# A change to a kernel

A Trainium2 kernel in Tile. Each change is traced through the code before it is run; then its result is given, and at the end why.

## The inputs

The reference program's inputs, by name, type and shape:

~~~text
x: float32 [2708, 128]
adj: float32 [2708, 2708]
L0_gnn_W: float32 [128, 128]
L0_gnn_b: float32 [128]
L1_gnn_Wq: float32 [1024, 128]
L1_gnn_Wk: float32 [1024, 128]
L1_gnn_Wv: float32 [1024, 128]
L1_gnn_Wo: float32 [128, 1024]
L2_gnn_W_n: float32 [128, 128]
L2_gnn_b_n: float32 [128]
L2_gnn_W_c: float32 [128, 128]
L2_gnn_b_c: float32 [128]
L2_gnn_gamma: float32 [128]
L2_gnn_beta: float32 [128]
L3_gnn_weight: float32 [128, 128]
L3_gnn_bias: float32 [128]
L3_gnn_w1: float32 [128, 256]
L3_gnn_b1: float32 [128]
~~~

## The kernel

This version passes the check below. Parts that the changes do not touch are left out, as marked.

~~~python
# ... lines 1 to 4 stand in the diff
from concourse.masks import make_identity
from concourse._compat import with_exitstack
FP = mybir.dt.float32
AF = mybir.ActivationFunctionType
ALU = mybir.AluOpType
AX = mybir.AxisListType
PSUM = bass.MemoryType.PSUM
DRAM = bass.MemoryType.DRAM
P = 128
BK = 512
HEAD = 8
GRP = 4
SLOT = 32
KS = 16
ROOM = (16, 9, 8, 7, 7, 7, 6, 6, 6, 5, 5, 5, 5, 4, 4, 4, 4, 3, 3, 3, 2, 2)
# ... lines 20 to 26 left out
C1, C2, C3, C4, C5 = (
    c * ALPHA**n
    for n, c in enumerate((2.6071958561, 3.3987033779, 2.9538204677, 1.9332496968, 1.0), 1)
# ... lines 30 to 56 left out
):
    nc = tc.nc
    N, C = x.shape
# ... lines 60 to 63 left out
    NG = C // GRP
    rows = _cuts(N, P)
    NT = len(rows)
    NF = N // P
    REM = N - NF * P
# ... lines 69 to 73 left out
    const = ctx.enter_context(tc.tile_pool(name="const", bufs=1))
    keep = ctx.enter_context(tc.tile_pool(name="keep", bufs=1))
    dram = ctx.enter_context(tc.tile_pool(name="dram", bufs=1, space=DRAM))
    ident = const.tile([P, P], FP, name="ident")
    make_identity(nc, ident)
    ones = const.tile([P, P], FP, name="ones")
    nc.gpsimd.memset(ones, 1.0)
# ... lines 81 to 90 left out
    for t, (r0, _) in enumerate(rows):
# ... lines 92 to 96 left out
    list_d = dram.tile([N, REC], I32, name="list_d")
# ... lines 98 to 102 left out
    def neighbours(t, sz, a):
# ... lines 104 to 113 left out
        nc.scalar.activation(
            a[:sz], a[:sz], AF.Relu, scale=-1.0, accum_out=below[:sz, t : t + 1]
        )
        yield
    def load_rows(eng, dst, src):
        if NF:
            eng.dma_start(dst[:, :NF], src[: NF * P].rearrange("(t p) c -> p t c", p=P))
        if REM:
            eng.dma_start(dst[:REM, NF], src[NF * P :])
    def store_rows(eng, dst, src):
        if NF:
            eng.dma_start(dst[: NF * P].rearrange("(t p) c -> p t c", p=P), src[:, :NF])
        if REM:
            eng.dma_start(dst[NF * P :], src[:REM, NF])
    load_rows(nc.sync, x_sb, x)
# ... lines 129 to 151 left out
    def norm_relu(pool, ps, name):
# ... lines 153 to 156 left out
        for t, (_, sz) in enumerate(rows):
# ... lines 158 to 163 left out
        for t, (_, sz) in enumerate(rows):
            nc.vector.tensor_scalar(
                h[:sz, t], x_sb[:sz, t], mv[:sz, t, 0:1], rstd[:sz, t : t + 1],
                ALU.subtract, ALU.mult,
            )
            nc.scalar.activation(h[:sz, t], h[:sz, t], AF.Relu)
        for t0, tw in _cuts(NT, 4):
            pt = ps.tile([P, BK], FP, name="ln_ps", tag="tr")
            s0 = rows[t0][0]
            w = rows[t0 + tw - 1][0] + rows[t0 + tw - 1][1] - s0
            for t in range(tw):
                sz = rows[t0 + t][1]
                nc.tensor.transpose(
                    pt[:, t * P : t * P + sz], h[:sz, t0 + t], ident[:sz, :sz]
                )
            nc.vector.tensor_copy(hT[:, s0 : s0 + w], pt[:, :w])
        return h, hT
    with ExitStack() as ph:
        lp = ph.enter_context(tc.tile_pool(name="l0", bufs=1))
# ... lines 183 to 185 left out
        ps = ph.enter_context(tc.tile_pool(name="l0_ps", bufs=3, space=PSUM))
# ... lines 187 to 196 left out
        def turned(t, a, both):
            sz = rows[t][1]
            at = tp.tile([P, NT, P], FP, name="a_tr")
            for m0, mw in _cuts(NT, 4):
                pt = ps.tile([P, 4, P], FP, name="a_ps", tag="tr")
                whole = sum(rows[m0 + m][1] == P for m in range(mw))
                for m in range(mw):
                    c0, cw = rows[m0 + m]
                    nc.tensor.transpose(pt[:cw, m, :sz], a[:sz, c0 : c0 + cw], ident[:sz, :sz])
                if whole:
                    if both and (m0 // 4) % 2:
                        nc.vector.tensor_copy(at[:, m0 : m0 + whole, :sz], pt[:, :whole, :sz])
                    else:
                        nc.scalar.copy(at[:, m0 : m0 + whole, :sz], pt[:, :whole, :sz])
                if whole < mw:
                    nc.scalar.copy(at[:REM, NF, :sz], pt[:REM, whole, :sz])
# ... lines 213 to 218 left out
        with tc.manual_schedule():
            nat = [rows_of_adj(t) for t in range(2)]
            for t, (_, sz) in enumerate(rows):
# ... lines 222 to 226 left out
            nc.vector.reciprocal(rstd, rstd)
            for t0, tw in _cuts(NT, 4):
                pt = ps.tile([P, BK], FP, name="ln_ps", tag="tr")
                s0 = rows[t0][0]
                w = rows[t0 + tw - 1][0] + rows[t0 + tw - 1][1] - s0
                for t in range(t0, t0 + tw):
                    sz = rows[t][1]
                    h = hp.tile([P, C], FP, name="h_0", bufs=6)
                    nc.vector.tensor_scalar(
                        h[:sz], x_sb[:sz, t], mv[:sz, t, 0:1], rstd[:sz, t : t + 1],
                        ALU.subtract, ALU.mult,
                    )
                    nc.scalar.activation(h[:sz], h[:sz], AF.Relu)
                    o = (t - t0) * P
                    nc.tensor.transpose(pt[:, o : o + sz], h[:sz], ident[:sz, :sz])
                nc.scalar.copy(hT[:, s0 : s0 + w], pt[:, :w])
            for t, (r0, sz) in enumerate(rows):
                pf = pm.tile([P, C], FP, name="fc_ps", tag="mm")
                nc.tensor.matmul(pf[:sz], hT[:, r0 : r0 + sz], w0_sb, start=True, stop=False)
                nc.tensor.matmul(pf[:sz], ones[0:1, :sz], b0_sb, start=False, stop=True)
                nc.scalar.copy(fc[:sz, t], pf[:sz])
# ... lines 248 to 251 left out
            def products(n):
                for _ in range(min(n, len(ready))):
                    t, m = ready.pop(0)
# ... lines 255 to 264 left out
            for t, (r0, sz) in enumerate(rows):
                if t + 2 < NT:
                    nat.append(rows_of_adj(t + 2))
                a = nat[t]
                nc.vector.reduce_sum(deg[:sz, t : t + 1], a[:sz], axis=AX.X)
# ... lines 270 to 272 left out
                nc.vector.reciprocal(d, d)
# ... lines 274 to 281 left out
            for t in range(STAY):
                nc.vector.scalar_tensor_tensor(
                    x_sb[:, t], sums0[t // 4][:, t % 4], dinv[:, t : t + 1], x_sb[:, t],
                    ALU.mult, ALU.add,
                )
            def product(t):
                sz = rows[t][1]
                at = there.pop(t)
                po = pm.tile([P, C], FP, name="l0_o", tag="mm")
                for m, (_, mz) in enumerate(rows):
# ... lines 292 to 294 left out
                nc.vector.scalar_tensor_tensor(
                    x_sb[:sz, t], po[:sz], dinv[:sz, t : t + 1], x_sb[:sz, t],
                    ALU.mult, ALU.add,
                )
            for t in range(STAY, NT):
                if t + 2 < NT:
                    nat.append(rows_of_adj(t + 2))
                there[t] = turned(t, nat[t - STAY], True)
                if t > STAY:
                    product(t - 1)
            product(NT - 1)
    VW = HEAD + 1
    QKV = 3 * HEAD + 1
    q_at, k_at, v_at = (slice(i * HEAD, (i + 1) * HEAD) for i in range(3))
    qkv_c = dram.tile([P, N + 1, QKV], FP, name="qkv_c")
# ... lines 310 to 316 stand in the diff
        if sh + n <= P:
            return [(0, n, sh, r)]
        return [(0, P - sh, sh, r), (P - sh, n, 0, r + 1)]
    def from_heads(eng, dst, src, d, t0, nt, n=P):
        for p0, p1, c, r in runs(d, t0, n):
            eng.dma_start(dst[p0:p1], src[c : c + p1 - p0, r : r + nt])
    def to_heads(eng, dst, src, d, t0, nt, n=P):
        for p0, p1, c, r in runs(d, t0, n):
            eng.dma_start(dst[c : c + p1 - p0, r : r + nt], src[p0:p1])
    top = keep.tile([P, 4], FP, name="top")
    most2 = keep.tile([P, 2, C], FP, name="most2")
    x1_d = dram.tile([N, C], FP, name="x1_d")
    store_rows(nc.sync, x1_d, x_sb)
    with ExitStack() as ph:
        lp = ph.enter_context(tc.tile_pool(name="l1p", bufs=1))
        wk_pool = ph.enter_context(tc.tile_pool(name="l1w", bufs=2))
        op = ph.enter_context(tc.tile_pool(name="l1o", bufs=2))
        ps = ph.enter_context(tc.tile_pool(name="l1p_ps", bufs=2, space=PSUM))
        pm = ph.enter_context(tc.tile_pool(name="l1p_pm", bufs=6, space=PSUM))
        def by_head(src, name):
# ... lines 337 to 339 left out
            for i0, iw in _cuts(KC, 4):
# ... lines 341 to 343 left out
                c0, cw = i0 * P // HEAD, iw * P // HEAD
                nc.vector.tensor_copy(
                    dst[:, :, c0 : c0 + cw],
# ... lines 347 to 349 left out
        wT = [
            by_head(w, f"wT{i}")
            for i, w in enumerate((wq, wk, wv))
        ]
        _, hT = norm_relu(lp, ps, "1")
# ... lines 355 to 357 left out
        for c0, cw in cols:
            ot = op.tile([P, BK, QKV], FP, name="qkv")
            nc.gpsimd.memset(ot[:, :, 3 * HEAD :], 1.0)
            for i in range(3):
                for e in range(HEAD):
                    pq = pm.tile([P, BK], FP, name="qkv_ps", tag="mm")
                    nc.tensor.matmul(
                        pq[:, :cw], wT[i][:, e], hT[:, c0 : c0 + cw], start=True, stop=True
                    )
                    scale = (C**-0.5, 1.0, 1.0)[i]
                    to = ot[:, :cw, i * HEAD + e]
                    if e % 2:
                        nc.scalar.mul(to, pq[:, :cw], scale)
                    else:
                        nc.vector.tensor_scalar_mul(to, pq[:, :cw], scale)
            nc.sync.dma_start(qkv_c[:, c0 : c0 + cw], ot[:, :cw])
    def load_wo(lp, wk_pool, ps, tag):
# ... lines 375 to 377 left out
        woT = lp.tile([P, HEAD, C], FP, name="woT")
        for k0, kw in _cuts(HEAD, 4):
            pt = ps.tile([P, 4, C], FP, name="wo_ps", tag="tr")
            for k in range(kw):
                nc.tensor.transpose(pt[:, k], wo_h[:, k0 + k], ident)
            nc.vector.tensor_copy(woT[:, k0 : k0 + kw], pt[:, :kw])
        return woT
    def project_out(op, ps, woT, t):
        r0, sz = rows[t]
# ... lines 387 to 393 stand in the diff
                nc.tensor.matmul(
                    po[:sz], o[:, :sz, k], woT[:, k], start=k == k0, stop=k == k0 + kw - 1
# ... lines 396 to 402 stand in the diff
        big = ph.enter_context(tc.tile_pool(name="l1_big", bufs=3))
        tm = ph.enter_context(tc.tile_pool(name="l1_tm", bufs=2))
        sm = ph.enter_context(tc.tile_pool(name="l1_sm", bufs=2))
        fp = ph.enter_context(tc.tile_pool(name="l1_f", bufs=2))
        yp = ph.enter_context(tc.tile_pool(name="l1_y", bufs=2))
        ftp = ph.enter_context(tc.tile_pool(name="l1_ft", bufs=8))
        ps_t = ph.enter_context(tc.tile_pool(name="l1_pst", bufs=2, space=PSUM))
        ps_m = ph.enter_context(tc.tile_pool(name="l1_psm", bufs=1, space=PSUM))
        ps_g = ph.enter_context(tc.tile_pool(name="l1_psg", bufs=2, space=PSUM))
        ps_q = ph.enter_context(tc.tile_pool(name="l1_psq", bufs=1, space=PSUM))
        cw = lp.tile([P, NT, KS], FP, name="c_w")
        B_W = 29
        def features(mul, k, b, f, kp=None):
            n, T = k.shape[:2]
            kp = k if kp is None else kp
# ... lines 418 to 422 left out
            nc.scalar.copy(b[:, :, 1:9], k)
            nc.scalar.copy(f[:, :, :8], k)
# ... lines 425 to 430 left out
            for a in range(2):
                mul(
                    crs[:, :, :, 2 * a : 2 * a + 2],
                    kh[:, :, :, 2:4],
                    ks[:, :, :, a : a + 1].to_broadcast([n, T, 2, 2]),
                )
            o = 8
            for h in range(2):
                mul(
                    f[:, :, o : o + 16].rearrange("p t (a b) -> p t a b", a=4),
                    kh[:, :, h, :, None].to_broadcast([n, T, 4, 4]),
                    inn[:, :, h, None, :4].to_broadcast([n, T, 4, 4]),
# ... lines 443 to 445 left out
            for a in range(2):
                mul(
                    three[:, :, :, a],
                    kh[:, :, :, 2 - 2 * a : 4 - 2 * a],
                    inn[:, :, :, 4 + a : 5 + a].to_broadcast([n, T, 2, 2]),
                )
            o += 8
            for src, w in ((inn, 6), (crs, 4)):
                for h in range(2):
                    mul(
                        f[:, :, o : o + 4 * w].rearrange("p t (a b) -> p t a b", a=w),
                        src[:, :, h, :, None].to_broadcast([n, T, w, 4]),
                        kh[:, :, 1 - h, None, :].to_broadcast([n, T, w, 4]),
# ... lines 459 to 461 left out
        def weights():
            W = lp.tile([P, B_ALL], FP, name="W")
            two = sm.tile([P, 1, HEAD], FP, name="w_k")
            nc.vector.tensor_scalar_add(
                two.rearrange("p o (c w) -> p (o c) w", w=2),
                ident[:, :4, None].to_broadcast([P, 4, 2]),
                1.0,
            )
            b = sm.tile([P, 1, B_W], FP, name="w_b")
            f = sm.tile([P, 1, F_ALL], FP, name="w_f")
            nc.vector.memset(b, 1.0)
            features(lambda o, x, y: nc.vector.tensor_tensor(o, x, y, ALU.mult), two, b, f)
            pt = ps_t.tile([P, BK], FP, name="w_t", tag="tr")
            nc.tensor.transpose(pt[:, :4], f[:4, 0], ident[:4, :4])
            y = sm.tile([P, 4], FP, name="w_y")
            nc.vector.tensor_copy(y, pt[:, :4])
            a = sm.tile([P, 4], FP, name="w_a")
            u = sm.tile([P, 4], FP, name="w_u")
            nc.vector.tensor_scalar(a, y, 1.5, None, ALU.is_gt)
            for low in (3.0, 6.0):
                nc.vector.tensor_scalar(u, y, low, None, ALU.is_gt)
                nc.vector.tensor_tensor(a, a, u, ALU.add)
            nc.vector.tensor_tensor(u, a, a, ALU.mult)
            nc.vector.tensor_tensor(u, u, a, ALU.subtract)
            d = sm.tile([P, 1], FP, name="w_d")
            nc.vector.reduce_sum(d, u, axis=AX.X)
            nc.vector.tensor_scalar(u, a, 4.0, 2.0, ALU.mult, ALU.add)
            nc.vector.tensor_tensor(u, u, d.to_broadcast([P, 4]), ALU.add)
            nc.vector.reciprocal(u, u)
            nc.vector.tensor_scalar_mul(u, u, 20.0 * C5)
            for h in range(2):
                o = 9 + 6 * h
                nc.vector.tensor_copy(
                    W[:, o : o + 4].rearrange("p (c w) -> p c w", w=2),
                    u[:, 2 * h : 2 * h + 2, None].to_broadcast([P, 2, 2]),
# ... lines 497 to 500 left out
            r = sm.tile([1, F_ALL], FP, name="w_r")
# ... lines 502 to 510 left out
            pt = ps_t.tile([P, BK], FP, name="w_t", tag="tr")
            nc.tensor.matmul(pt[:, :1], r, ones[0:1, 0:1], start=True, stop=True)
            m = sm.tile([P, 1], FP, name="w_m")
            nc.vector.tensor_copy(m, pt[:, :1])
            nc.vector.tensor_scalar_mul(W, W, m)
            nc.vector.memset(W[:8, 0:1], C1)
            nc.vector.memset(W[:8, 1:9], C2)
            nc.vector.memset(W[:8, 9:], 0.0)
            return W
        def prepare(g, got):
# ... lines 521 to 527 stand in the diff
                nc.gpsimd.tensor_tensor(sq, raw[:, :, :, at], raw[:, :, :, at], ALU.mult)
                yield
                n2 = sm.tile([P, GRP, NT], FP, name="n2")
                nc.vector.reduce_sum(n2, sq, axis=AX.X)
                nc.vector.tensor_reduce(
                    most2[:, e, g * GRP : (g + 1) * GRP], n2, axis=AX.X, op=ALU.max
# ... lines 534 to 550 stand in the diff
            yield
        def sums(g, ro):
            vs = got[g][1]
# ... lines 554 to 564 stand in the diff
                from_heads(nc.sync, raw[:, i], qkv_c, g * GRP + i, 0, NT)
            yield "loaded"
            kv = lp.tile([P, NT, GRP, 2, HEAD], FP, name="n_kv", tag="n_kv")
            qn = lp.tile([P, NT, GRP, HEAD], FP, name="n_q")
            for dst, src in (
                (kv[:, :, :, 0], k_at),
                (kv[:, :, :, 1], v_at),
                (qn, q_at),
            ):
# ... lines 574 to 576 left out
            hs = slice(g * GRP, (g + 1) * GRP)
            store_rows(
                nc.sync,
                kv_n[:, hs].rearrange("n i k -> n (i k)"),
                kv.rearrange("p t i e k -> p t (i e k)"),
            )
            store_rows(
                nc.sync, q_n[:, hs].rearrange("n i k -> n (i k)"), qn.rearrange("p t i k -> p t (i k)")
            )
            yield
        def search(t):
# ... lines 588 to 590 left out
            yield "loaded"
            yield from neighbours(t, sz, a)
        def ahead(gens):
            gens = list(gens)
            next(gens[0])
            yield
            for a, b in zip(gens, gens[1:] + [None]):
                for n, _ in enumerate(a):
                    yield
                    if n == 0 and b is not None:
                        next(b)
                        yield
        def in_order():
            B = KS + 1
            cnt = sm.tile([P, NT], FP, name="s_cnt")
            on = lp.tile([P, NT, KS], FP, name="s_on", tag="r_on")
            nc.vector.tensor_scalar(on, nval, 0.0, None, ALU.is_gt)
            nc.vector.reduce_sum(cnt, on, axis=AX.X)
            ki = tm.tile([P, B, NT], I32, name="s_ki", tag="tmp")
            nc.gpsimd.iota(ki, pattern=[[-1, B], [0, NT]], base=KS, channel_multiplier=0)
            ui = tm.tile([P, P], I32, name="s_ui", tag="c_q")
            nc.gpsimd.iota(ui, pattern=[[1, P]], base=0, channel_multiplier=-1)
            yield
            up = tm.tile([P, P], FP, name="s_up", tag="c_q")
            nc.vector.tensor_copy(up, ui)
            nc.vector.tensor_scalar(up, up, 0.0, None, ALU.is_gt)
            is_in = tm.tile([P, B, NT], FP, name="s_in", tag="tmp")
            nc.vector.tensor_copy(is_in, ki)
            nc.vector.tensor_tensor(
                is_in, is_in, cnt[:, None].to_broadcast([P, B, NT]), ALU.is_equal
# ... lines 621 to 623 left out
            W = B * NT
            pt = ps_t.tile([P, BK], FP, name="s_tot", tag="tr")
            nc.tensor.matmul(pt[:, :W], ones, flat_in, start=True, stop=True)
            acc = [big.tile([P, W], FP, name=f"s_acc{i}", tag="big") for i in range(2)]
            nc.vector.memset(acc[0][:, :1], 0.0)
            nc.vector.tensor_copy(acc[0][:, 1:], pt[:, : W - 1])
            pt = ps_t.tile([P, BK], FP, name="s_pre", tag="tr")
# ... lines 631 to 634 left out
            a, b = acc
            w = 1
            while w < W:
                nc.vector.tensor_copy(b[:, :w], a[:, :w])
                nc.vector.tensor_tensor(b[:, w:], a[:, w:], a[:, : W - w], ALU.add)
# ... lines 640 to 642 left out
            nc.vector.tensor_tensor(a, a, pre, ALU.add)
            nc.vector.tensor_tensor(a, a, flat_in, ALU.mult)
            place = sm.tile([P, NT], FP, name="s_place")
            nc.vector.reduce_sum(
                place, a.rearrange("p (b t) -> p t b", t=NT), axis=AX.X
            )
            at = sm.tile([P, NT], I32, name="s_at")
            nc.vector.tensor_copy(at, place)
            yield
            for t, (_, sz) in enumerate(rows):
                nc.gpsimd.indirect_dma_start(
                    out=list_d,
                    out_offset=bass.IndirectOffsetOnAxis(ap=at[:sz, t : t + 1], axis=0),
# ... lines 656 to 660 left out
            load_rows(nc.sync, srt, list_d)
            for _ in range(4):
# ... lines 663 to 665 left out
            for t, room in enumerate(ROOM):
# ... lines 667 to 669 left out
            nc.vector.tensor_reduce(
                full, over.rearrange("p t k -> p (t k)"), axis=AX.X, op=ALU.max
            )
            yield
        S = 2
        def from_neighbours():
            nc.scalar.activation(cw, s_val, AF.Exp, scale=2.0)
            yield
            yield
            nc.vector.tensor_scalar_add(cw, cw, -1.0)
            todo = [(t, s0, w) for t in range(NT) for s0, w in _cuts(ROOM[t], S)]
            qs, kvs, cs, accs = {}, {}, {}, {}
            done = []
            def load(b):
                t, s0, w = todo[b]
                r0, sz = rows[t]
                if s0 == 0:
                    qs[t] = tm.tile([P, C, HEAD], FP, name="c_q", tag="c_q")
                    nc.gpsimd.indirect_dma_start(
# ... lines 689 to 691 left out
                        in_offset=bass.IndirectOffsetOnAxis(ap=s_row[:sz, t], axis=0),
                    )
                kvs[b] = big.tile([P, S, C, 2, HEAD], FP, name="c_kv", tag="big")
                for e in range(w):
                    nc.gpsimd.indirect_dma_start(
# ... lines 697 to 699 left out
                        in_offset=bass.IndirectOffsetOnAxis(
                            ap=s_nbr[:sz, t, s0 + e : s0 + e + 1], axis=0
                        ),
                    )
            def logits(b):
                t, s0, w = todo[b]
                sz = rows[t][1]
                cs[b] = sm.tile([P, S, C], FP, name="c_c")
                for e in range(w):
                    z = tm.tile([P, C, HEAD], FP, name="c_z", tag="tmp")
                    nc.vector.tensor_tensor(
                        z[:sz], kvs[b][:sz, e, :, 0], qs[t][:sz], ALU.mult
                    )
# ... lines 713 to 753 stand in the diff
                while done:
                    t = done.pop()
                    sz = rows[t][1]
                    nc.gpsimd.indirect_dma_start(
                        out=more_n.rearrange("n c k -> n (c k)"),
                        out_offset=bass.IndirectOffsetOnAxis(ap=s_row[:sz, t], axis=0),
                        in_=accs.pop(t)[:sz].rearrange("p c k -> p (c k)"),
# ... lines 761 to 766 stand in the diff
                    load(b + 1)
                    yield
                if b < len(todo):
                    yield from logits(b)
                store()
# ... lines 772 to 818 stand in the diff
            while gens:
                for gen in list(gens):
                    try:
                        next(gen)
                        yield
                    except StopIteration:
                        gens.remove(gen)
# ... lines 826 to 851 stand in the diff
        bqs = [lp.tile([P, NT, B_W], FP, name=f"bq{i}") for i in range(2)]
        for b in bks + bqs:
            nc.gpsimd.memset(b, 1.0)
        def mul_v(o, x, y):
            nc.vector.tensor_tensor(o, x, y, ALU.mult)
        def mul_g(o, x, y):
            nc.gpsimd.tensor_tensor(o, x, y, ALU.mult)
        got = []
        fks, ys, fqs, fts, pms, mws, ros = {}, {}, {}, {}, {}, {}, {}
        def keys(d, h):
            t0, t1 = parts[h]
            T = t1 - t0
            raw = got[d // GRP][0][:, d % GRP, t0:t1]
# ... lines 865 to 867 left out
            y = ys[d, h] = yp.tile([P, TM, VW, B_ALL], FP, name="y")
            mul_g(
                y[:, :T],
                b[:, :T, None, :B_ALL].to_broadcast([P, T, VW, B_ALL]),
                raw[:, :, 2 * HEAD :, None].to_broadcast([P, T, VW, B_ALL]),
            )
        def queries(d):
# ... lines 875 to 878 left out
            nc.scalar.copy(kp, k)
            features(mul_v, k, bqs[d % 2], fqs[d], kp)
        def moments(d, h, n0, n1):
            if d not in pms:
                pms[d] = ps_m.tile([P, BK], FP, name="m_ps")
            for t in range(*parts[h])[n0:n1]:
                sz, m = rows[t][1], t - parts[h][0]
                nc.tensor.matmul(
                    pms[d][:, : B_ALL * VW],
# ... lines 888 to 892 left out
        def weighted(d):
            mws[d] = sm.tile([P, VW, B_ALL], FP, name="mw")
            nc.vector.tensor_tensor(
                mws[d],
                pms.pop(d)[:, : B_ALL * VW].rearrange("p (k b) -> p k b", k=VW),
                W[:, None].to_broadcast([P, VW, B_ALL]),
                ALU.mult,
            )
        chunks = [(h, a, min(4, b - a)) for h, (b0, b1) in enumerate(parts)
                  for a, b in [(x, b1) for x in range(b0, b1, 4)]]
        NCH = len(chunks)
        def turn(d, c):
            h, t0, n = chunks[c]
            pt = ps_t.tile([P, 4, P], FP, name="f_ps", tag="tr")
            for m in range(n):
                nc.tensor.transpose(pt[:, m], fqs[d][:, t0 + m], ident)
            fts[d, c] = ftp.tile([P, 4, P], FP, name="fT")
            nc.scalar.copy(fts[d, c][:, :n], pt[:, :n])
        def evaluate(d, c):
            h, t0, n = chunks[c]
            g, i = d // GRP, d % GRP
            if g not in ros:
                ros[g] = kp.tile([P, NT, GRP, VW], FP, name="o_raw")
            pg = ps_g.tile([P, 4, BK // 2], FP, name="g_ps")
            ft = fts.pop((d, c))
            for m in range(n):
                nc.tensor.matmul(
                    pg[:, m, : B_ALL * VW],
# ... lines 921 to 925 left out
            z = tm.tile([P, 4, VW, B_ALL], FP, name="z")
            nc.vector.tensor_tensor(
                z[:, :n],
                pg[:, :n, : B_ALL * VW].rearrange("p t (k b) -> p t k b", k=VW),
                bqs[d % 2][:, t0 : t0 + n, None, :B_ALL].to_broadcast([P, n, VW, B_ALL]),
                ALU.mult,
            )
            nc.vector.reduce_sum(
                ros[g][:, t0 : t0 + n, i],
                z[:, :n],
                axis=AX.X,
            )
        with tc.manual_schedule():
# ... lines 939 to 944 stand in the diff
                while len(got) <= d // GRP:
                    run(soon.pop(0))
                keys(d, h)
                if (d % GRP, h) == (0, 0) and d // GRP + 1 < NG:
                    soon.append(prepare(d // GRP + 1, got))
            begin(0, 0)
            begin(0, 1)
            queries(0)
            for c in range(NCH):
# ... lines 954 to 961 left out
            for d in range(D):
                for c in range(NCH):
# ... lines 964 to 966 left out
                    if c == per:
                        begin(d + 2, 0)
                    if d + 1 < D:
                        moments(d + 1, h, at * step_n, (at + 1) * step_n)
                        if c == NCH - 1:
                            weighted(d + 1)
                    evaluate(d, c)
                    if d + 1 < D:
# ... lines 975 to 995 stand in the diff
        g_l = ph.enter_context(tc.tile_pool(name="l1g_l", bufs=1, space=PSUM))
        g_t = ph.enter_context(tc.tile_pool(name="l1g_t", bufs=1, space=PSUM))
        g_o = ph.enter_context(tc.tile_pool(name="l1g_o", bufs=1, space=PSUM))
        q_f = dram.tile([N, P, HEAD], FP, name="q_f")
        k_f = dram.tile([N, P, HEAD], FP, name="k_f")
        v_f = dram.tile([N, P, VW], FP, name="v_f")
        o_f = dram.tile([N, P, HEAD], FP, name="o_f")
        nc.vector.memset(top, 0.0)
        p2 = gp.tile([C, 2], FP, name="p2")
        for e in range(2):
            pt = g_t.tile([P, BK], FP, name="g_tr", tag="tr")
            nc.tensor.transpose(pt[:C, :P], most2[:, e], ident)
            nc.vector.tensor_reduce(p2[:, e : e + 1], pt[:C, :P], axis=AX.X, op=ALU.max)
        nc.vector.tensor_tensor(top[:, 0:1], p2[:, 0:1], p2[:, 1:2], ALU.mult)
        nc.vector.tensor_tensor(top[:, 1:2], p2[:, 0:1], p2[:, 1:2], ALU.max)
        nc.vector.tensor_reduce(top[:, 2:3], nval, axis=AX.XY, op=ALU.max)
        nc.vector.tensor_reduce(top[:, 3:4], nval, axis=AX.XY, op=ALU.min)
        nc.vector.tensor_scalar_mul(top[:, 3:4], top[:, 3:4], -1.0)
        low = gp.tile([P, 1], FP, name="low")
        nc.vector.tensor_reduce(low, below, axis=AX.X, op=ALU.max)
        nc.vector.tensor_tensor(top[:, 3:4], top[:, 3:4], low, ALU.max)
        nc.vector.tensor_tensor(top[:, 3:4], top[:, 3:4], full, ALU.max)
        pt = g_t.tile([P, BK], FP, name="g_tr", tag="tr")
        nc.tensor.transpose(pt[:4, :P], top, ident)
        t4 = gp.tile([4, 1], FP, name="top4")
        nc.vector.tensor_reduce(t4, pt[:4, :P], axis=AX.X, op=ALU.max)
        pt = g_t.tile([P, BK], FP, name="g_tr", tag="tr")
# ... lines 1023 to 1029 left out
        nc.vector.tensor_tensor(bnd[:, 4:5], bnd[:, 4:5], bnd[:, 2:3], ALU.mult)
        nc.vector.tensor_scalar(bnd[:, 1:2], bnd[:, 1:2], MOST**2, None, ALU.is_le)
        nc.vector.tensor_tensor(bnd[:, 4:5], bnd[:, 4:5], bnd[:, 1:2], ALU.mult)
        nc.vector.tensor_scalar(bnd[:, 5:6], bnd[:, 3:4], 0.0, None, ALU.is_le)
        nc.vector.tensor_scalar(ovf, bnd[:, 5:6], -1.0, 1.0, ALU.mult, ALU.add)
        pt = g_t.tile([P, BK], FP, name="g_tr", tag="tr")
        nc.tensor.matmul(pt[:, :1], ones[0:1], bnd[:, 5:6], start=True, stop=True)
        nc.vector.tensor_copy(few, pt[:, :1])
        nc.vector.tensor_tensor(bnd[:, 4:5], bnd[:, 4:5], bnd[:, 5:6], ALU.mult)
        flag = gp.tile([1, 2], I32, name="flag")
        nc.vector.tensor_scalar(flag[:, 0:1], bnd[:, 4:5], -1.0, 1.0, ALU.mult, ALU.add)
        nc.vector.tensor_scalar(
            flag[:, 1:2], bnd[:, 4:5], -float(C), float(C), ALU.mult, ALU.add
# ... lines 1043 to 1053 left out
        def flat(src):
            return src.rearrange("r c h -> (r c) h")
        with tc.For_i(0, heads) as d:
            nat = []
            for src in (q_f, k_f, v_f):
                a = gp.tile([P, NT, src.shape[2]], FP, name=f"g_nat{len(nat)}")
                f = flat(src)[bass.ds(d * N, N)]
                load_rows(nc.sync, a, f)
                nat.append(a)
            q, k, v = nat
            kT = gp.tile([HEAD, N], FP, name="g_kT")
            for t, (r0, sz) in enumerate(rows):
# ... lines 1066 to 1069 left out
            for t, (r0, sz) in enumerate(rows):
# ... lines 1071 to 1077 left out
                for c, (c0, cw) in enumerate(cols):
                    nc.tensor.matmul(
                        pl[:sz, c, :cw], qT[:, :sz], kT[:, c0 : c0 + cw], start=True, stop=True
                    )
                    nc.vector.scalar_tensor_tensor(
                        an[:sz, c0 : c0 + cw],
                        pl[:sz, c, :cw],
                        0.5,
                        an[:sz, c0 : c0 + cw],
                        ALU.mult,
                        ALU.add,
                    )
                mx = gw.tile([P, 1], FP, name="g_mx")
                nc.vector.tensor_reduce(mx[:sz], an[:sz], axis=AX.X, op=ALU.max)
                nc.vector.tensor_scalar_mul(mx[:sz], mx[:sz], -2.0)
                nc.scalar.activation(an[:sz], an[:sz], AF.Exp, bias=mx[:sz], scale=2.0)
                po = g_o.tile([P, VW], FP, name="g_acc")
                for m, (m0, mz) in enumerate(rows):
# ... lines 1096 to 1104 left out
                rs = gw.tile([P, 1], FP, name="g_rs")
                nc.vector.reciprocal(rs[:sz], po[:sz, HEAD:])
                nc.vector.tensor_scalar_mul(o[:sz, t], po[:sz, :HEAD], rs[:sz])
            store_rows(nc.sync, flat(o_f)[bass.ds(d * N, N)], o)
        with tc.For_i(0, once):
            for r0, sz in rows:
                b = gw.tile([P, P, HEAD], FP, name="bounce", tag="b")
                nc.sync.dma_start(b[:, :sz], o_f[r0 : r0 + sz].rearrange("r c h -> c r h"))
                nc.sync.dma_start(o_c[:, r0 : r0 + sz], b[:, :sz])
            load_rows(nc.sync, x_sb, x1_d)
            woT = load_wo(gp, gp, g_t, "wo")
            for t in range(NT):
                for _ in project_out(gw, g_t, woT, t):
                    pass
    with ExitStack() as ph:
        lp = ph.enter_context(tc.tile_pool(name="l2", bufs=1))
        wk_pool = ph.enter_context(tc.tile_pool(name="l2w", bufs=2))
        ap = ph.enter_context(tc.tile_pool(name="l2_adj", bufs=4))
        ps = ph.enter_context(tc.tile_pool(name="l2_ps", bufs=2, space=PSUM))
# ... lines 1124 to 1129 left out
        nc.vector.tensor_tensor(bias, bias, bc_sb, ALU.add)
# ... lines 1131 to 1133 left out
        nc.vector.tensor_tensor(di, di, deg, ALU.add)
        nc.vector.reciprocal(di, di)
        diB = lp.tile([P, N], FP, name="diB")
        for t, (r0, sz) in enumerate(rows):
# ... lines 1138 to 1140 left out
            nc.tensor.matmul(pd[:, :sz], ones[:sz], dg[:sz, :sz], start=True, stop=True)
            nc.scalar.copy(diB[:, r0 : r0 + sz], pd[:, :sz])
        ag = lp.tile([C, N], FP, name="ag")
        with tc.tile_pool(name="l2_pa", bufs=1, space=PSUM) as pa:
# ... lines 1145 to 1159 left out
        for c, (c0, cw) in enumerate(cols):
# ... lines 1161 to 1174 left out
        for c, (c0, cw) in enumerate(cols):
# ... lines 1176 to 1185 left out
    with ExitStack() as ph:
        lp = ph.enter_context(tc.tile_pool(name="l3", bufs=1))
# ... lines 1188 to 1194 left out
        with tc.tile_pool(name="l3w", bufs=1) as wk_pool, tc.tile_pool(
            name="l3_pw", bufs=4, space=PSUM
        ) as ps, tc.tile_pool(name="l3_tab", bufs=4) as tp:
# ... lines 1198 to 1241 left out
        with tc.tile_pool(name="l3_more", bufs=2) as mp, tc.tile_pool(
            name="l3_once", bufs=1
        ) as m1, tc.tile_pool(name="l3_mps", bufs=1, space=PSUM) as ps:
# ... lines 1245 to 1324 left out
        gp = ph.enter_context(tc.tile_pool(name="l3_g", bufs=4))
# ... lines 1326 to 1335 left out
        sm = ph.enter_context(tc.tile_pool(name="l3_sm", bufs=2))
        ps = ph.enter_context(tc.tile_pool(name="l3_ps", bufs=3, space=PSUM))
        pm = ph.enter_context(tc.tile_pool(name="l3_pm", bufs=3, space=PSUM))
        for t, (_, sz) in enumerate(rows):
# ... lines 1340 to 1391 left out
~~~

## The check

Each version is built for the chip and then run in the instruction-level simulator with its race detector on. The run must end, and the outputs must be finite and agree with the reference within bounds. A version can fail by a data race, a semaphore race, a deadlock, NaN or inf, wrong values, a read of memory that it has not written, or a refusal by the build. The simulator fills memory that was never written with NaN and refuses most reads of bytes that still belong to an earlier tile. Tile gives a tile its slot at its first write; tiles of one tag take their slots in the order in which the code first writes them, while other ready work may be reordered; a deadlock over slots is found when the kernel is built.

## Change 1, to the kernel above

~~~diff
--- before.py
+++ after.py
@@ -1,4 +1,5 @@
 from contextlib import ExitStack
+from itertools import chain
 import concourse.bass as bass
 import concourse.tile as tile
 from concourse import mybir
@@ -310,7 +311,7 @@
     o_c = dram.tile([P, N, HEAD], FP, name="o_c")
     q_n = dram.tile([N, C, HEAD], FP, name="q_n")
     kv_n = dram.tile([N, C, 2 * HEAD], FP, name="kv_n")
-    more_n = dram.tile([N, C, VW], FP, name="more_n")
+    more_n = dram.tile([NT * P, C, VW], FP, name="more_n")
     o_g = dram.tile([NG, P, GRP * NT * VW], FP, name="o_g")
     def runs(d, t0, n=P):
         sh, r = d * N % P, d * N // P + t0
@@ -387,7 +388,7 @@
         o = op.tile([P, P, HEAD], FP, name="o_cr", tag="tmp")
         nc.sync.dma_start(o[:, :sz], o_c[:, r0 : r0 + sz])
         for _ in range(AHEAD):
-            yield
+            yield "loaded"
         for k0, kw in _cuts(HEAD, 2):
             po = ps.tile([P, C], FP, name="l1_o", tag="tr")
             for k in range(k0, k0 + kw):
@@ -396,7 +397,8 @@
                 )
             nc.vector.tensor_tensor(x_sb[:sz, t], x_sb[:sz, t], po[:sz], ALU.add)
             yield
-    AHEAD = 8
+    AHEAD = 1
+    WAIT = 3
     with ExitStack() as ph:
         lp = ph.enter_context(tc.tile_pool(name="l1_c", bufs=1))
         kp = ph.enter_context(tc.tile_pool(name="l1_k", bufs=2))
@@ -521,7 +523,7 @@
             raw = kp.tile([P, GRP, NT, QKV], FP, name="raw")
             for i in range(GRP):
                 from_heads(nc.sync, raw[:, i], qkv_c, g * GRP + i, 0, NT)
-            for _ in range(AHEAD):
+            for _ in range(8):
                 yield
             for e, at in enumerate((q_at, k_at)):
                 sq = lp.tile([P, GRP, NT, HEAD], FP, name="sq")
@@ -534,17 +536,11 @@
                 )
                 yield
             v = raw[:, :, :, 2 * HEAD :]
-            part = sm.tile([P, GRP, VW], FP, name="v_part")
-            nc.vector.reduce_sum(
-                part, v[:, :, :NF].rearrange("p i t k -> p i k t"), axis=AX.X
-            )
-            if REM:
-                nc.vector.tensor_tensor(part[:REM], part[:REM], v[:REM, :, NF], ALU.add)
-            yield
             pt = ps_t.tile([P, BK], FP, name="v_t", tag="tr")
-            nc.tensor.matmul(
-                pt[:, : GRP * VW], ones, part.rearrange("p i k -> p (i k)"), start=True, stop=True
-            )
+            for t, (_, sz) in enumerate(rows):
+                nc.tensor.matmul(
+                    pt[:, : GRP * VW], ones[:sz], v[:sz, :, t], start=t == 0, stop=t == NT - 1
+                )
             vs = sm.tile([P, GRP, VW], FP, name="v_sum")
             nc.vector.tensor_copy(vs.rearrange("p i k -> p (i k)"), pt[:, : GRP * VW])
             got.append((raw, vs))
@@ -554,11 +550,7 @@
             nc.gpsimd.tensor_tensor(
                 ro, ro, vs[:, None].to_broadcast([P, NT, GRP, VW]), ALU.add
             )
-            flat = ro.rearrange("p t i k -> p (t i k)")
-            w = NF * GRP * VW
-            nc.sync.dma_start(o_g[g, :, :w], flat[:, :w])
-            if REM:
-                nc.sync.dma_start(o_g[g, :REM, w:], flat[:REM, w:])
+            nc.sync.dma_start(o_g[g], ro.rearrange("p t i k -> p (t i k)"))
         def by_node(g):
             raw = big.tile([P, GRP, NT, QKV], FP, name="n_raw", tag="big")
             for i in range(GRP):
@@ -713,41 +705,37 @@
                     yield
                     nc.vector.reduce_sum(cs[b][:sz, e], z[:sz], axis=AX.X)
                     yield
+            def weigh(b):
+                t, s0, w = todo[b]
+                sz = rows[t][1]
+                c = cs[b]
+                nc.scalar.activation(c[:sz, :w], c[:sz, :w], AF.Exp)
+                for e in range(w):
+                    nc.scalar.activation(
+                        c[:sz, e], c[:sz, e], AF.Copy, scale=cw[:sz, t, s0 + e : s0 + e + 1]
+                    )
             def values(b):
                 t, s0, w = todo[b]
-                r0, sz = rows[t]
+                sz = rows[t][1]
                 c, kv = cs.pop(b), kvs.pop(b)
                 if s0 == 0:
                     accs[t] = lp.tile([P, C, VW], FP, name="c_acc", tag="n_kv")
                 acc = accs[t]
-                nc.vector.tensor_tensor(
-                    c[:sz, :w],
-                    c[:sz, :w],
-                    cw[:sz, t, s0 : s0 + w, None].to_broadcast([sz, w, C]),
-                    ALU.mult,
-                )
                 for e in range(w):
-                    first = s0 + e == 0
-                    z = acc[:, :, :HEAD]
-                    if not first:
-                        z = tm.tile([P, C, HEAD], FP, name="c_z", tag="tmp")
+                    z = acc
+                    if s0 + e:
+                        z = tm.tile([P, C, VW], FP, name="c_v", tag="tmp")
+                    nc.scalar.copy(z[:sz, :, HEAD], c[:sz, e])
                     nc.vector.tensor_tensor(
-                        z[:sz],
+                        z[:sz, :, :HEAD],
                         kv[:sz, e, :, 1],
                         c[:sz, e, :, None].to_broadcast([sz, C, HEAD]),
                         ALU.mult,
                     )
                     yield
-                    if first:
-                        nc.vector.tensor_copy(acc[:sz, :, HEAD], c[:sz, e])
-                        continue
-                    nc.vector.tensor_tensor(
-                        acc[:sz, :, :HEAD], acc[:sz, :, :HEAD], z[:sz], ALU.add
-                    )
-                    nc.vector.tensor_tensor(
-                        acc[:sz, :, HEAD], acc[:sz, :, HEAD], c[:sz, e], ALU.add
-                    )
-                    yield
+                    if s0 + e:
+                        nc.vector.tensor_tensor(acc[:sz], acc[:sz], z[:sz], ALU.add)
+                        yield
                 if s0 + w == ROOM[t]:
                     done.append(t)
             def store():
@@ -761,6 +749,12 @@
                         in_offset=None,
                     )
             load(0)
+            if REM:
+                none = tm.tile([P, C * VW], FP, name="none", tag="tmp")
+                nc.gpsimd.memset(none, 0.0)
+                nc.sync.dma_start(
+                    more_n[N:].rearrange("n c k -> n (c k)"), none[: NT * P - N]
+                )
             yield
             for b in range(len(todo) + 1):
                 if b + 1 < len(todo):
@@ -772,47 +766,35 @@
                 if b:
                     yield from values(b - 1)
                 if b < len(todo):
-                    t, _, w = todo[b]
-                    sz = rows[t][1]
-                    nc.scalar.activation(cs[b][:sz, :w], cs[b][:sz, :w], AF.Exp)
+                    weigh(b)
             store()
             yield
             yield
         def normalise(g):
-            w = GRP * VW
             ro = tm.tile([P, NT, GRP, VW], FP, name="r_raw", tag="tmp")
             co = tm.tile([P, NT, GRP, VW], FP, name="r_more", tag="c_q")
-            flat = ro.rearrange("p t i k -> p (t i k)")
-            nc.sync.dma_start(flat[:, : NF * w], o_g[g, :, : NF * w])
-            if REM:
-                nc.sync.dma_start(flat[:REM, NF * w :], o_g[g, :REM, NF * w :])
-            hs = slice(g * GRP, (g + 1) * GRP)
-            load_rows(
-                nc.sync,
+            nc.sync.dma_start(ro.rearrange("p t i k -> p (t i k)"), o_g[g])
+            nc.sync.dma_start(
                 co.rearrange("p t i k -> p t (i k)"),
-                more_n[:, hs].rearrange("n i k -> n (i k)"),
+                more_n[:, g * GRP : (g + 1) * GRP].rearrange("(t p) i k -> p t (i k)", p=P),
             )
             for _ in range(AHEAD):
-                yield
+                yield "loaded"
             rs = sm.tile([P, NT, GRP], FP, name="r_rs")
             on = lp.tile([P, GRP, NT, HEAD], FP, name="r_on")
+            nc.vector.tensor_tensor(ro, ro, co, ALU.add)
+            yield
+            nc.vector.reciprocal(rs, ro[:, :, :, HEAD])
+            nc.vector.tensor_tensor(
+                on.rearrange("p i t k -> p t i k"),
+                ro[:, :, :, :HEAD],
+                rs[:, :, :, None].to_broadcast([P, NT, GRP, HEAD]),
+                ALU.mult,
+            )
             for t0, nt, sz in ((0, NF, P), (NF, 1, REM)):
-                if not (nt and sz):
-                    continue
-                ts = slice(t0, t0 + nt)
-                nc.vector.tensor_tensor(ro[:sz, ts], ro[:sz, ts], co[:sz, ts], ALU.add)
-                yield
-                nc.vector.reciprocal(rs[:sz, ts], ro[:sz, ts, :, HEAD])
-                yield
-                nc.vector.tensor_tensor(
-                    on[:sz, :, ts].rearrange("p i t k -> p t i k"),
-                    ro[:sz, ts, :, :HEAD],
-                    rs[:sz, ts, :, None].to_broadcast([sz, nt, GRP, HEAD]),
-                    ALU.mult,
-                )
-                for i in range(GRP):
-                    to_heads(nc.sync, o_c, on[:sz, i, ts], g * GRP + i, t0, nt, sz)
-                yield
+                for i in range(GRP if sz else 0):
+                    to_heads(nc.sync, o_c, on[:sz, i, t0 : t0 + nt], g * GRP + i, t0, nt, sz)
+            yield
         woT = load_wo(lp, big, ps_t, "big")
         def by_turns(a, b):
             gens = [a, b]
@@ -826,26 +808,39 @@
         first = by_turns(
             ahead(search(t) for t in range(NT)), ahead(by_node(g) for g in range(NG))
         )
-        beside = [(in_order(), -1), (from_neighbours(), -1)]
+        first = chain(first, in_order(), from_neighbours())
+        beside = []
         done = 0
+        late = []
         for t, (r0, sz) in enumerate(rows):
             need = min((((r0 + sz) * P - 1) // N) // GRP, NG - 1)
             while done <= need:
-                beside.append((normalise(done), done))
+                beside.append((normalise(done), done, True))
                 done += 1
-            beside.append((project_out(tm, ps_t, woT, t), need))
-        def step(gens, summed):
-            while gens and gens[0][1] < summed:
-                try:
-                    next(gens[0][0])
+                while late and late[0][1] <= done - 3:
+                    beside.append(late.pop(0))
+            late.append((project_out(tm, ps_t, woT, t), need, False))
+        beside += late
+        under_way = []
+        def step(n, summed):
+            if len(under_way) < 2 and beside and beside[0][1] < summed:
+                gen, need, norm = beside[0]
+                if norm or all(e[2] > need for e in under_way):
+                    beside.pop(0)
+                    under_way.append([gen, n + WAIT, need if norm else NG])
+                    next(gen)
                     return True
-                except StopIteration:
-                    gens.pop(0)
+            while under_way and under_way[0][1] <= n:
+                if next(under_way[0][0], "done") != "done":
+                    return True
+                under_way.pop(0)
+            return False
         def run(gen):
             for _ in gen:
                 pass
         mid = NT // 2
         parts = [(0, mid), (mid, NT)]
+        PACE = 1.45
         TM = max(b - a for a, b in parts)
         W = weights()
         bks = [lp.tile([P, TM, B_W], FP, name=f"bk{i}") for i in range(2)]
@@ -939,6 +934,7 @@
             D = NG * GRP
             run(prepare(0, got))
             soon = []
+            n, owed = 0, 0
             def begin(d, h):
                 if d >= D:
                     return
@@ -975,21 +971,24 @@
                         turn(d + 1, c)
                     if soon and next(soon[0], "done") == "done":
                         soon.pop(0)
-                    for _ in range(2):
-                        if first is not None:
-                            try:
-                                next(first)
-                            except StopIteration:
-                                first = None
-                        else:
-                            step(beside, max(d // GRP - 1, 0))
+                    n += 1
+                    owed += PACE
+                    while owed >= 1 and first is not None:
+                        owed -= 1
+                        if next(first, "done") == "done":
+                            first = None
+                    if first is None:
+                        owed = 0
+                        for _ in range(3):
+                            step(n, max(d // GRP - 1, 0))
                 g = d // GRP
                 if d % GRP == GRP - 1:
                     sums(g, ros.pop(g))
                 if d + 2 < D:
                     queries(d + 2)
-            while step(beside, NG):
-                pass
+            while beside or under_way:
+                if not step(n, NG):
+                    n += 1
     with ExitStack() as ph:
         gp = ph.enter_context(tc.tile_pool(name="l1g", bufs=1))
         gw = ph.enter_context(tc.tile_pool(name="l1g_w", bufs=2))
~~~

### Trace

1. Hunks in order.
- Import of `chain`.
- `more_n` grows from N to NT*P rows.
- `project_out` yields "loaded". `AHEAD` becomes 1, and `WAIT = 3` is new.
- `prepare` keeps its 8 waits. `part` and its reductions go, and NT matmuls accumulate into `v_t` (pool `ps_t`, tag "tr").
- `sums` stores the whole of `ro` into `o_g[g]`.
- `weigh` is new (ScalarE Exp, then Copy with a pointer scale). `values` uses a `[P, C, VW]` tile `c_v`, tag "tmp".
- A zero tile `none` (tag "tmp") is stored to `more_n[N:]`.
- `normalise` loads and computes all NT blocks on 128 partitions.
- `first` is a chain. `beside` is reordered through `late`, and `step` keeps up to two entries in `under_way`.
- The main loop uses `PACE`, and the tail loop is new.

2. Sizes. `ROOM` has 22 entries, one per t, so NT = 22 and N lies in 2689..2816. `top[:, 0:1]` filled from `p2` of C partitions and `o_cr` of P go with C = 128, so NG = 32 and D = 128. Take N = 2708 as a sample: NF = 21, REM = 20, NT*P = 2816.

3. Value sum. Is `v[:sz, :, t]` a legal moving operand? Its shape is [sz, 4, 9], with strides NT*QKV and 1, and partitions come from dim 0. The output `pt[:, :36]` takes 144 bytes of one bank, 36 columns against the limit of 512. `ones[:sz]` is [sz, 128], so M = 128 on every trip. Trip 0 has K = 128 and start, trip 10 neither flag, trip 21 K = 20 and stop. The Trainium skill's PSUM page has the first matmul clear the bits over the bank and quadrants it writes; all four quadrants are written and no other group uses the tile. No yield falls between the trips, so no other "tr" tile interleaves. Rows 20..127 of block 21 are excluded by `:sz`, so the sum is the old one. The output is 2-D and the moving operand 3-D with equal counts; whether the builder compares ranks is not printed, a small remaining doubt.

4. `o_g`. Are rows past REM in block 21 written in `ro`? `evaluate` writes `ros[g][:, t0 : t0 + n, i]` on all partitions from `pg[:, :n]`; `turn` transposes the full `fqs[d][:, t0 + m]`. `raw` is loaded by `from_heads` with n = P for all NT blocks. For head 127 at N = 2708: sh = 127*2708 % 128 = 108 and r = 2686, so block 21 touches columns 2707 and 2708, the last within N + 1. The writer of column N is in a left-out part, but the old `features` and the old full-width add already consume those values. Sizes agree: GRP*NT*VW = 792 both ways.

5. `more_n`. Are rows 2708..2815 written before `normalise` reads them? `none` is memset on all partitions, then `none[: NT * P - N]` (108 rows, 1152 floats each) goes to `more_n[N:]`. Rows 0..2707 come from the scatter through `s_row[:sz, t]`. All of this is emitted in `from_neighbours`, and Tile records the dependencies of writes and reads. The rearrange "(t p) i k" needs a multiple of 128, and 2816 is one. `none` is read by its DMA at once and frees its slot.

6. Padding arithmetic. Can `reciprocal(rs, ro[..., HEAD])` hit zero? Padded queries are the next head's rows or column N, and the denominator adds the count N held in `vs`, with `co` zero there. That gives a finite value, and `to_heads` stores only `on[:sz, ...]`. The operands have three free dims: 22, 4, 8.

7. `weigh`. The old order was Exp, then multiply by `cw`. Now Exp covers `c[:sz, :w]`, then Copy scales each e by the [sz, 1] operand `cw[:sz, t, s0+e : s0+e+1]`. The Trainium skill's ScalarE page gives out = func(scale*in + bias) with scale allowed per partition, so the product is the same. `weigh(b)` comes after `logits(b)` and before `values(b)`.

8. `values`. For s0+e = 0, `z = acc`: ScalarE writes column 8 and VectorE columns 0..7, so every element of `acc[:sz]` is written. Later trips write the whole of `c_v[:sz]` and add it. For b = 1 in tile 0, s0 = 2, so e = 0 takes the `c_v` path; the last e of room 16 appends to `done`. The next `acc` (`n_kv`, one slot) is first written after `store()` emitted the scatter of the previous one. `c_z` and `c_v` share two "tmp" slots, but each is consumed before the next phase. `c_c` has b and b-1 alive, which is two.

9. Space. The "tmp" maximum goes from 1024 floats to 1152, so 512 B times 2, less two 144 B `v_part` slots: below 1 KiB net. The total cannot be formed from the printed lines.

10. Does `first` finish before the heads end? If not, `beside` would never see `more_n` filled. Parts (0, 11) and (11, 22) give chunks of 4, 4, 3 each, so NCH = 6; 768 chunks at 1.45 give about 1113 steps. `from_neighbours`: the batches are 8+5+4+12+9+12+8+6+2 = 66 and the entries 121. Visible yields are 65 for loads, 242 for logits, 2*121 - 22 = 220 for values and about 6 more: 533. That leaves 580 for `in_order`, 32 `by_node` and 22 `search` generators. Their yields are partly left out; 32*5 and 22*6 give about 292. The slack looks real, though not fully provable. The chain is lazy, so `in_order` runs only after all searches.

11. Gate on `sums`. `step(n, max(d // GRP - 1, 0))` starts an entry when need < summed. At d//GRP = 30, summed = 29, and groups 0..29 are already summed. The tail passes NG after every `sums`.

12. Can a projection read `o_c` before its normalisations? A projection enters `beside` once `late[0][1] <= done - 3`, hence after norms 0..need+2, or at the end. It starts only if `all(e[2] > need ...)`, so no norm at or below need is still under way, and entries leave only on "done", after `to_heads`. Projections carry NG and block none.

13. Slots with two entries. The second entry only does its first `next`, the loads. It takes "tmp" and, for a norm, "c_q", two slots each. `r_on` has a single slot in `lp`: is it double-claimed? Only `under_way[0]` passes "loaded", so B writes `on` after A is popped with all its DMAs emitted. A third entry starts only when the length is below 2, so its slot wait points at earlier instructions. No cycle forms.

14. Tail loop. When `step` returns False, n rises by 1. A waiting head has limit n+3 and is reached; a blocked projection has a norm under way that ends. When all is popped, both lists are empty and the loop stops. `next(gen, "done")` never meets a yielded "done": the yields are None or "loaded".

15. Forecast. No step reaches a certain fault. The riskiest new access is `normalise` reading the padded rows of `more_n` and `o_g`. It is closed by the store of `none[: NT * P - N]` and by the full-partition write of `ros[g]`. Remaining doubts are the rank of the matmul operand, the hidden yield counts and the small SBUF growth. A pass is expected.

Verdict before the run: it passes the check (chance of passing: 80 in 100).

### Result

The version passed the check. It also gave the right result on a Trainium2 chip.

## Why change 1 passed

A near version produced NaN or inf:

~~~text
NonfiniteError: o_c_1895 has 44416 nan elements, 33.88671875%
~~~

From that version to this one:

~~~diff
--- before.py
+++ after.py
@@ -812,16 +812,23 @@
         beside = []
         done = 0
+        late = []
         for t, (r0, sz) in enumerate(rows):
             need = min((((r0 + sz) * P - 1) // N) // GRP, NG - 1)
             while done <= need:
-                beside.append((normalise(done), done))
+                beside.append((normalise(done), done, True))
                 done += 1
-            beside.append((project_out(tm, ps_t, woT, t), need))
+                while late and late[0][1] <= done - 3:
+                    beside.append(late.pop(0))
+            late.append((project_out(tm, ps_t, woT, t), need, False))
+        beside += late
         under_way = []
         def step(n, summed):
             if len(under_way) < 2 and beside and beside[0][1] < summed:
-                under_way.append([beside.pop(0)[0], n + WAIT])
-                next(under_way[-1][0])
-                return True
+                gen, need, norm = beside[0]
+                if norm or all(e[2] > need for e in under_way):
+                    beside.pop(0)
+                    under_way.append([gen, n + WAIT, need if norm else NG])
+                    next(gen)
+                    return True
             while under_way and under_way[0][1] <= n:
                 if next(under_way[0][0], "done") != "done":
@@ -834,5 +841,5 @@
         mid = NT // 2
         parts = [(0, mid), (mid, NT)]
-        PACE = 2
+        PACE = 1.45
         TM = max(b - a for a, b in parts)
         W = weights()
@@ -969,7 +976,5 @@
                     while owed >= 1 and first is not None:
                         owed -= 1
-                        cnt=globals().setdefault("CNT",[0]); cnt[0]+=1
                         if next(first, "done") == "done":
-                            print("PIECES", cnt, n)
                             first = None
                     if first is None:
~~~

The place most easily broken is `o_c`. A projection's first `next` emits `nc.sync.dma_start(o[:, :sz], o_c[:, r0 : r0 + sz])`, while a normalisation emits its `to_heads` stores only after its "loaded" yield. Tile orders accesses by the order the code emits them, so a load emitted before its store cannot wait for it.

The near version started any second entry at once: `under_way.append([beside.pop(0)[0], n + WAIT])`. For t = 0, `need` is 16383 // 2708 // 4 = 1, so its queue held `normalise(0)`, `normalise(1)`, then the projection. That load was emitted with `normalise(1)` still open.

The message fits exactly. 44416 / 0.3388671875 = 131072 = 128 * 128 * 8, one block of `o_c`. Group 1 starts at head 4, flat position 4 * 2708 = 10832, and (16384 - 10832) * 8 = 44416. Group 0's part was already stored.

The deciding rule, from the code and the message, is that every store a load needs must be emitted before it. `all(e[2] > need for e in under_way)` ensures this: a norm at or below `need` must be finished. `late[0][1] <= done - 3` puts later norms in front, so the gate need not stall. `PACE` and the counter do not explain the NaN.

The trace in hindsight. The forecast was right. Step 12 decided it: it asked whether a projection can read `o_c` before its normalisations and closed that with `all(e[2] > need ...)`, the line the near version lacks. The sample N = 2708 of step 2 is confirmed by the NaN count. Step 15 called the padded `more_n` and `o_g` rows the riskiest access; they are sound, but the near failure lay in step 12's place. The pass settles the operand rank doubt of step 3, the SBUF growth of step 9 and whether the added entries of step 13 stall. Step 10 rested on guessed yields for left-out code, `32*5` and `22*6`; the pass shows only that the pace sufficed.

To carry over. When generators that store and load a DRAM tensor are overlapped by starting the next one early, check for each early load that every generator storing its rows has emitted its last store, not merely been started.
